# A change to a kernel

A Trainium2 kernel in raw Bass. Each change is traced through the code before it is run; then its result is given, and at the end why.

## The inputs

From the reference program:

~~~python
kernel_name = 'mk_recurrent_d1_jaxref_r4_9e49bf'
~~~

The reference program's inputs, by name, type and shape:

~~~text
L0_attn_hidden_states: float32 [4, 512, 512]
L0_attn_slope_rate: float32 [16, 1, 1]
L0_attn_w_qkv: float32 [6144, 512]
L0_attn_w_gate: float32 [2048, 512]
L0_attn_w_out: float32 [512, 2048]
L0_attn_norm_w: float32 [2048]
L0_ffn_router_weight: float32 [64, 512]
L0_ffn_router_bias: float32 [64]
L0_ffn_expert_bias: float32 [64, 512]
~~~

## The kernel

This version passes the check below. Parts that the changes do not touch are left out, as marked.

~~~python
from contextlib import ExitStack
import numpy as np
import concourse.bass as bass
from concourse import mybir
ALU = mybir.AluOpType
ACT = mybir.ActivationFunctionType
F32 = mybir.dt.float32
F32R = mybir.dt.float32r
AX = mybir.AxisListType.X
P = 128
B, N, H = 4, 512, 512
NH, HD = 16, 128
KT = H // P
PAIRS = NH // 2
E = 64
# ... lines 16 to 21 stand in the diff
QK = (QK0, QK1)
CW = (512, 384, 256, 128)
CP = (0, 512, 896, 1152)
CS = (0, 512, 1024, 1280)
class Lane:
    def __init__(self, sem):
        self.sem, self.count, self.queue, self.known = sem, 0, [], {}
    def wait_list(self, after):
        need = {}
        for ev in after:
            lane, v, _ = ev
            if self.known.get(lane, 0) >= v:
                continue
            if any(o is not ev and o[2].get(lane, 0) >= v and (o[0], o[1]) != (lane, v) for o in after):
                continue
            need[lane] = max(need.get(lane, 0), v)
        for lane, v, known in after:
            for k, kv in known.items():
                if self.known.get(k, 0) < kv:
                    self.known[k] = kv
            if self.known.get(lane, 0) < v:
                self.known[lane] = v
        return [(lane.sem, v) for lane, v in need.items()]
    def do(self, make, *after, mark=True):
        self.queue.append((self.wait_list([a for a in after if a]), make, (self.sem, 1) if mark else None))
        if not mark:
            return None
        self.count += 1
        known = dict(self.known)
        known[self] = self.count
        return (self, self.count, known)
    def dma(self, port, out, in_, *after):
        def make(eng):
            return eng.dma_start(out, in_)
        self.queue.append((self.wait_list([a for a in after if a]), make, (port.sem, 16)))
        port.count += 16
        known = dict(self.known)
        known[port] = port.count
        return (port, port.count, known)
# ... lines 61 to 69 left out
        self.sem, self.count = sem, 0
class Ring:
    def __init__(self, n):
        self.free = [(i, ()) for i in range(n)]
    def take(self):
        return self.free.pop(0)
    def give(self, i, *evs):
        self.free.append((i, evs))
def build(nc, x, w, slope, norm_w, rw, rb, eb, ident_in, steps_in, out):
    gscr = nc.dram_tensor("gscr", (B * N, H), F32, kind="Internal").ap()
    dscr = nc.dram_tensor("dscr", (NH, P + N), F32, kind="Internal").ap()
    dtab = nc.dram_tensor("dtab", (NH, P, N), F32, kind="Internal").ap()
    with ExitStack() as ctx:
        def sb(name, shape, dt=F32):
            return ctx.enter_context(nc.sbuf_tensor(name, shape, dt))
        def sem(name):
            return ctx.enter_context(nc.semaphore(name))
        xh, xl = sb("xh", [P, 3, KT, N], F32R), sb("xl", [P, 3, KT, N], F32R)
        wh, wl = sb("wh", [P, 5, 1024], F32R), sb("wl", [P, 5, 1024], F32R)
        vh, vl = sb("vh", [P, 6, 256], F32R), sb("vl", [P, 6, 256], F32R)
        qh, ql = sb("qh", [P, N], F32R), sb("ql", [P, N], F32R)
# ... lines 91 to 97 stand in the diff
        T = sb("T", [P, 4, N])
        D = sb("D", [P, 2, 2, N])
        sg = sb("sg", [P, 2, N])
        yacc = sb("yacc", [P, 2, 4, H])
        ss = sb("ss", [P, 2, N])
        sq = sb("sq", [P, 2, N])
        xs = sb("xs", [P, NX, H])
        lg = sb("lg", [P, 4, E])
        ex = sb("ex", [P, 4, E])
        en = sb("en", [P, 4, E])
        rest = sb("rest", [P, E])
        wt = sb("wt", [P, E])
        ident = sb("ident", [P, P])
        ebase = sb("ebase", [P, E])
        mhalf = sb("mhalf", [P, 4])
        ones = sb("ones", [P, 1])
        dexp = sb("dexp", [P, E])
        dval = sb("dval", [P, E])
# ... lines 116 to 122 stand in the diff
        rstd = sb("rstd", [P, 16])
        mx = sb("mx", [P, 4])
        top = sb("top", [P, TOP])
        es = sb("es", [P, 4])
        s8 = sb("s8", [P, 1])
        ra = sb("ra", [P, 16, 2])
        vo = sb("vo", [P, 2, 4])
        ro = sb("ro", [P, 2, 4])
        psR = ctx.enter_context(nc.psum_tensor("psR", [P, 4, 512], F32))
        psS = ctx.enter_context(nc.psum_tensor("psS", [P, 1536], F32))
        psO = ctx.enter_context(nc.psum_tensor("psO", [P, 512], F32))
        pe, act, dve, pool = (Lane(sem(n)) for n in ("pe_done", "act_done", "dve_done", "pool_done"))
        sp = Lane(None)
        xs_port = [Port(sem(f"xs{i}")) for i in range(NX)]
        raw_port = [Port(sem(f"raw{i}")) for i in range(2)]
        d_port = [Port(sem(f"d{i}")) for i in range(2)]
        y_port = [[Port(sem(f"y{i}_{t}")) for t in range(4)] for i in range(2)]
        dscr_port = Port(sem("dscr_w"))
        def once(name, dst, src, *after):
            return sp.dma(Port(sem(name)), dst, src, *after)
        ring = Ring(4)
        tring = Ring(4)
        xring = Ring(NX)
        rring = Ring(2)
        sqring = Ring(2)
        def f32(ap):
# ... lines 149 to 207 stand in the diff
            src = bass.AP(tensor=dscr.tensor, offset=2 * p0 * (P + N) + P,
                          ap=[[P + N, 2 * (p1 - p0)], [-1, P], [1, N]])
            ev = once(f"dtab{p0}", dtab[2 * p0:2 * p1], src, *dscr_ev)
            for p in range(p0, p1):
# ... lines 212 to 217 stand in the diff
            bank, free = ring.take()
            ws = [slice(off + k * P, off + (k + 1) * P) for k in range(KT)]
# ... lines 220 to 226 stand in the diff
        def settle():
            while owed:
                owed.pop(0)()
        def silu(bank, ev, hi_ap, lo_ap, done):
            t, free = tring.take()
            e = act.do(lambda a: a.activation(T[:, t, :], psR[:, bank, :], ACT.Sigmoid), ev, *free)
            e = dve.do(lambda v: v.tensor_mul(T[:, t, :], psR[:, bank, :], T[:, t, :]), e)
            ring.give(bank, e)
            settle()
            def split():
                hi = act.do(lambda a: a.activation(hi_ap, T[:, t, :], ACT.Copy), e)
                ready[done] = lo = dve.do(lambda v: v.tensor_sub(lo_ap, T[:, t, :], f32(hi_ap)), hi)
                tring.give(t, lo)
            owed.append(split)
        ready = {}
        def vslot(s, t):
            return (s % 2) * 2 + t if t < 2 else 2 + t
        def values(s, t0, slot):
            bank, free = ring.take()
            for j in range(2):
                tk = slice((t0 + j) * P, (t0 + j + 1) * P)
                wv = [slice(k * 256, k * 256 + 256) for k in range(KT)]
# ... lines 249 to 256 stand in the diff
                 vl[:, i:i + 2, :].rearrange("p t n -> p (t n)"), ("v", s, t0 // 2))
        s_free = [None]
        def scores(qk_ready):
            evs = []
            for c in range(4):
                ks, o = slice(c * P, (c + 1) * P), psS[:, CS[c]:CS[c] + CW[c]]
                ops = [(kh[:, ks], qh[:, c * P:]), (kh[:, ks], ql[:, c * P:]), (kl[:, ks], qh[:, c * P:])]
                evs.append(group(o, ops, (qk_ready, s_free[0]) if c == 0 else ()))
            return [evs[0], evs[1], evs[3], evs[3]]
        def decayed(evs, wi, hh):
            done, pend = [None] * 4, None
            def finish(c, t, e):
                o = slice(CP[c], CP[c] + CW[c])
                e = act.do(lambda a: a.activation(ph[:, o], T[:, t, :CW[c]], ACT.Copy), e)
                e = dve.do(lambda v: v.tensor_sub(pl[:, o], T[:, t, :CW[c]], f32(ph[:, o])), e)
                tring.give(t, e)
                done[c] = e
            def decay(c, t, free):
                return dve.do(lambda v: v.tensor_mul(T[:, t, :CW[c]], psS[:, CS[c]:CS[c] + CW[c]],
                                                     D[:, wi % 2, hh, :CW[c]]), evs[c], d_ready[wi], *free)
            for c in range(4):
                t, free = tring.take()
                e = decay(c, t, free)
                settle()
                if pend:
                    finish(*pend)
                pend = (c, t, e)
            s_free[0] = d_used[wi] = e
            finish(*pend)
            return done
        o_free, sg_free, ss_ev = [()], {}, {}
        def mix(s, hh, p_ready):
            for c in range(4):
                i, hs = vslot(s, c), slice(hh * P, hh * P + P)
                o, ps = psO[:, c * P:], slice(CP[c], CP[c] + CW[c])
                ops = [(vh[:, i, hs], ph[:, ps]), (vl[:, i, hs], ph[:, ps]), (vh[:, i, hs], pl[:, ps])]
                for j, (l, r) in enumerate(ops):
                    ev = pe.do(mm(o, l, r, c == 0 and j == 0, c == 3 and j == 2),
                               *((p_ready[c], ready[("v", s, c // 2)]) if j == 0 else ()),
                               *(o_free[0] if c == 0 and j == 0 else ()), mark=c == 3 and j == 2)
            return ev
        def gated(u, s, hh, head, ev, sig, first):
            t, free = tring.take()
            z = dve.do(lambda v: v.scalar_tensor_tensor(T[:, t, :], psO[:, :], nw[:, head:head + 1],
# ... lines 301 to 315 stand in the diff
            else:
                a = pool.do(lambda g: g.tensor_add(ss[:, y, :], ss[:, y, :], sq[:, j, :]), q, ss_ev.get(y))
            ss_ev[y] = a
            sqring.give(j, a)
        def gate(u, slot, hh):
            bank, ev = project(slot, GG, hh * 512)
            e = act.do(lambda a: a.activation(sg[:, u % 2, :], psR[:, bank, :], ACT.Sigmoid), ev, sg_free.get(u - 2))
            ring.give(bank, e)
            return e
        y_ev = {}
        def rms(y):
            for t in range(4):
                ev = pe.do(mm(psO[:, t:t + 1], ss[:, y, t * P:(t + 1) * P], ones[:, :], True, True),
                           *((ss_ev[y], ones_ev) + o_free[0] if t == 0 else ()), mark=t == 3)
            ss_ev[y] = ev
            e = dve.do(lambda v: v.tensor_scalar(vo[:, y, :], psO[:, 0:4], 1.0 / (NH * HD), RMS_EPS,
                                                 ALU.mult, ALU.add), ev)
            o_free[0] = (e,)
            rms_ev[y] = pool.do(lambda g: g.tensor_tensor(ro[:, y, :], vo[:, y, :], mhalf[:, :], ALU.pow),
                                e, mhalf_ev)
        rms_ev, held = {}, {}
        def out_tile(bank, t, heads, after):
            tk = slice(t * P, (t + 1) * P)
            for hh in heads:
                wo = slice(hh * 512, hh * 512 + 512)
                ops = [(zh[:, hh, tk], wh[:, OO, wo]), (zh[:, hh, tk], wl[:, OO, wo]), (zl[:, hh, tk], wh[:, OO, wo])]
                for j, (l, r) in enumerate(ops):
                    ev = pe.do(mm(psR[:, bank, :], l, r, hh == 0 and j == 0, hh == 1 and j == 2),
                               *(after if hh == heads[0] and j == 0 else ()), mark=j == 2)
            w_used[OO] = ev
            return ev
        def add_tile(y, t, bank, ev, first):
            acc = yacc[:, y, t, :]
            if first:
                e = dve.do(lambda v: v.tensor_copy(acc, psR[:, bank, :]), ev, y_ev.get((y, t)))
            else:
                e = dve.do(lambda v: v.tensor_add(acc, psR[:, bank, :], acc), ev, y_ev.get((y, t)))
            ring.give(bank, e)
            y_ev[(y, t)] = e
# ... lines 355 to 365 stand in the diff
                held[tt] = raw[:, i, 0:512], raw[:, i, 512:1024], (ld,), lambda e: rring.give(i, e)
            else:
                i, ldx = load_x(tt)
                j, free = xring.take()
                ldg = sp.dma(xs_port[j], xs[:, j, :], gscr[rows, :], g_ev[tt], *free)
                def give(e):
                    xring.give(i, e)
                    xring.give(j, e)
                held[tt] = xs[:, i, :], xs[:, j, :], (ldx, ldg), give
        def finish_tile(y, tt):
            t = tt % 4
            acc = yacc[:, y, t, :]
            xt, gt, landed, give = held.pop(tt)
            e = dve.do(lambda v: v.scalar_tensor_tensor(acc, acc, ro[:, y, t:t + 1], gt, ALU.mult, ALU.mult),
                       y_ev[(y, t)], rms_ev[y], *landed)
# ... lines 381 to 421 stand in the diff
            b, k = divmod(tt, 4)
            prev = rt.get("top_done")
            e = dve.do(lambda v: v.max(top[:, :], lg[:, k, :]), ex_ev[b], prev)
            e = dve.do(lambda v: v.match_replace(rest[:, :], top[:, :], lg[:, k, :], TAKEN), e)
            wv = dve.do(lambda v: v.scalar_tensor_tensor(wt[:, :], rest[:, :], TAKEN / 2, ex[:, k, :],
                                                         ALU.is_lt, ALU.mult), e)
            hi = act.do(lambda a: a.activation(whl[:, 0:E], wt[:, :], ACT.Copy), wv, rt.get("whl_free"))
            e = dve.do(lambda v: v.tensor_reduce(s8[:, :], wt[:, :], AX, ALU.add), wv)
            e = dve.do(lambda v: v.tensor_mul(ra[:, tt, 0:1], s8[:, :], ra[:, tt, 1:2]), e, rt["sums"])
            lo = dve.do(lambda v: v.tensor_sub(whl[:, E:2 * E], wt[:, :], f32(whl[:, 0:E])), hi)
            rt["top_done"] = rt["whl"] = lo
        def router_turn(tt):
            bank, free = ring.take()
            ev = pe.do(lambda p: p.transpose(psR[:, bank, 0:P], f32(whl[:, :]), ident[:, :]), rt["whl"], *free)
            rt["whl_free"] = ev
            e = act.do(lambda a: a.activation(wT[:, :], psR[:, bank, 0:P], ACT.Copy), ev, rt.get("wT_free"))
            ring.give(bank, e)
            rt["wT"] = e
        def router_out(tt, i, ld):
            bank, free = ring.take()
            ev = group(psR[:, bank, :], [(wT[:, :], eh[:, :]), (wT[:, :], el[:, :])], (rt["wT"], e_ready) + free)
            rt["wT_free"] = ev
            nx = normalise(tt, i, ld)
            t, tfree = tring.take()
            e = dve.do(lambda v: v.tensor_scalar(T[:, t, :], xs[:, i, :], ra[:, tt, 0:1], None, ALU.mult), nx, *tfree)
            e = dve.do(lambda v: v.scalar_tensor_tensor(T[:, t, :], psR[:, bank, :], ra[:, tt, 1:2], T[:, t, :],
                                                        ALU.mult, ALU.add), e, ev)
            ring.give(bank, e)
            sg_e = act.do(lambda a: a.activation(xs[:, i, :], T[:, t, :], ACT.Sigmoid), e)
            e = dve.do(lambda v: v.tensor_mul(xs[:, i, :], xs[:, i, :], T[:, t, :]), sg_e)
            tring.give(t, e)
            g_ev[tt] = sp.dma(xs_port[i], gscr[tt * P:(tt + 1) * P, :], xs[:, i, :], e)
            xring.give(i, g_ev[tt])
# ... lines 455 to 462 stand in the diff
        sl_ev = once("slope_in", sl[:, :], bass.AP(tensor=slope.tensor, offset=0, ap=[[1, NH], [0, 8], [1, 1]]))
# ... lines 464 to 497 stand in the diff
        wi_of = [s // 2 if s < 16 else (s - 2) // 2 for s in range(S)]
        xslot = {0: 0, 1: 1, 2: 2, 3: 0}
        pend = {}
        def later(u, fn):
            pend.setdefault(u, []).append(fn)
        def prep_tile(tt, u, slot):
            later(u - 2.5, lambda: held.__setitem__(tt, load_x(tt)))
            later(u - 2, lambda: stat(tt, *held[tt]))
            later(u - 1, lambda: held.__setitem__(tt, (held[tt][0], normalise(tt, *held[tt]))))
            later(u, lambda: xpose(tt, *held[tt], slot, x_used.get(slot)))
        def router(b, u):
            slot = xslot[b]
            later(u, lambda: router_logits(b, slot))
            later(u + 1, lambda: router_shift(b))
            later(u + 2, lambda: router_exp(b))
            for t in range(4):
                tt, v = b * 4 + t, u + 3 + 2 * t
                later(v, lambda tt=tt: router_top(tt))
                later(v + 0.5, lambda tt=tt: held.__setitem__(tt, load_x(tt)))
                later(v + 1.2, lambda tt=tt: router_turn(tt))
                later(v + 1, lambda tt=tt: router_out(tt, *held[tt]))
        router(0, 4)
        router(1, 14)
# ... lines 521 to 535 stand in the diff
            i, free = xring.take()
            held["r"] = i, sp.dma(xs_port[i], xs[:, i, 0:KT * E], rw, *free)
            j, free = xring.take()
            ld = sp.dma(xs_port[j], xs[0:E, j, :], eb, *free)
            held["e"] = j, sp.dma(xs_port[j], xs[E:P, j, :], eb, ld)
        def split_router():
# ... lines 542 to 549 stand in the diff
            e_ready = dve.do(lambda v: v.tensor_sub(el[:, :], xs[:, j, :], f32(eh[:, :])), hi)
            xring.give(j, e_ready)
        r_ready = e_ready = None
        later(1.5, load_router)
        later(3, split_router)
        def hook(u):
            for fn in pend.pop(u, ()):
                fn()
        p_ready = None
        sig = {}
        def finish_head(u):
            s, hh = divmod(u, 2)
            p, b = order[s]
            ev = mix(s, hh, p_ready)
            gated(u, s, hh, 2 * p + hh, ev, sig[u], p == (0 if s < 16 else PAIRS - 1) and hh == 0)
        for s in range(S):
            p, b = order[s]
            slot, wi = xslot[b], wi_of[s]
            new_pair = s > 0 and wi_of[s - 1] != wi
            last_of_pair = s + 1 < S and wi_of[s + 1] != wi
# ... lines 570 to 608 stand in the diff
                if hh == 0 and s > 0:
                    first, last = (0, PAIRS - 1) if s - 1 < 16 else (PAIRS - 1, 0)
                    project_out((s - 1) % 2, order[s - 1][0] == first)
                    if order[s - 1][0] == last:
                        rms((s - 1) % 2)
                if last_of_pair and hh == 0:
                    split_piece(wi + 1, VV)
                hook(u)
                hook(u + 0.5)
        y, b = (S - 1) % 2, order[S - 1][1]
# ... lines 619 to 636 stand in the diff
            @block.tensor
            def _(e):
                pe.play(e)
            @block.scalar
            def _(e):
                act.play(e)
            @block.vector
            def _(e):
                dve.play(e)
            @block.gpsimd
            def _(e):
                pool.play(e)
            @block.sync
            def _(e):
                sp.play(e)
                for port in xs_port + [dscr_port]:
                    e.wait_ge(port.sem, port.count)
                for lane, v, _ in ends:
                    e.wait_ge(lane.sem, v)
def kernel(L0_attn_hidden_states, L0_attn_slope_rate, L0_attn_w_qkv, L0_attn_w_gate, L0_attn_w_out, L0_attn_norm_w,
# ... lines 657 to 661 left out
    wq = as_np(L0_attn_w_qkv).reshape(PAIRS, 2, 3, HD, KT, P)
    wg = as_np(L0_attn_w_gate).reshape(PAIRS, 2, HD, KT, P)
    wo = as_np(L0_attn_w_out).reshape(H, PAIRS, 2, HD)
    w = np.empty((PAIRS, 5, P, 1024), wq.dtype)
    for i, piece in enumerate(QK):
        w[:, piece, :, 0:512] = wq[:, i, 1].transpose(0, 3, 2, 1).reshape(PAIRS, P, 512)
        w[:, piece, :, 512:1024] = wq[:, i, 0].transpose(0, 3, 2, 1).reshape(PAIRS, P, 512)
    w[:, VV] = wq[:, :, 2].transpose(0, 4, 3, 1, 2).reshape(PAIRS, P, 1024)
    w[:, GG] = wg.transpose(0, 4, 1, 3, 2).reshape(PAIRS, P, 1024)
    w[:, OO] = wo.transpose(1, 3, 2, 0).reshape(PAIRS, P, 1024)
    arrays = {
        "x": as_np(L0_attn_hidden_states).reshape(B * N, H),
# ... lines 674 to 689 left out
~~~

## The check

Each version is built for the chip and then run in the instruction-level simulator with its race detector on. The run must end, and the outputs must be finite and agree with the reference within bounds. A version can fail by a data race, a semaphore race, a deadlock, NaN or inf, wrong values, a read of memory that it has not written, or a refusal by the build. The simulator fills memory that was never written with NaN and refuses most reads of bytes that still belong to an earlier tile. The race detector takes semaphore waits and drains, with what follows from them, as order. Queue order serves between TensorE's matmuls and transposes, except in the row-tile case below; on another engine it does not order a compute instruction's write after an earlier compute instruction's read, whatever the distance. It also counts as data races, when nothing orders them, two engines on one PSUM bank and 32-partition quadrant, reads included; two matmuls from different row tiles of one tiling mode into one bank and quadrant; and two Pool instructions in which different Q7 cores both read or both write the same 16 partitions, the cores being counted from each operand's start partition. A wait on an engine's compute instruction covers its earlier compute instructions. Most reads of SBUF or PSUM bytes last written under another tensor's name are refused, padding included.

## Change 1, to the kernel above

~~~diff
--- before.py
+++ after.py
@@ -16,6 +16,7 @@
 TOP = 8
 NX = 6
 TAKEN = -3e38
+WARM = 3
 LN_EPS = 1e-5
 RMS_EPS = 1e-6
 QK0, VV, QK1, GG, OO = range(5)
@@ -91,7 +92,7 @@
         kh, kl = sb("kh", [P, N], F32R), sb("kl", [P, N], F32R)
         ph, pl = sb("ph", [P, 1280], F32R), sb("pl", [P, 1280], F32R)
         zh, zl = sb("zh", [P, 2, N], F32R), sb("zl", [P, 2, N], F32R)
-        rh, rl = sb("rh", [P, KT, E], F32R), sb("rl", [P, KT, E], F32R)
+        rhl = sb("rhl", [P, KT, 2 * E], F32R)
         eh, el = sb("eh", [P, H], F32R), sb("el", [P, H], F32R)
         whl, wT = sb("whl", [P, 2 * E], F32R), sb("wT", [P, P], F32R)
         raw = sb("raw", [P, 2, 1024])
@@ -116,7 +117,7 @@
         dzero = sb("dzero", [NH, P])
         sl = sb("sl", [P, 1])
         nw = sb("nw", [P, NH])
-        rbias = sb("rbias", [E, 1])
+        rbias = sb("rbias", [P, 1])
         st = sb("st", [P, 4, 6])
         mv = sb("mv", [P, 16, 2])
         ve = sb("ve", [P, 16])
@@ -149,59 +150,73 @@
             return ap.bitcast(F32)
         def mm(o, l, r, start, stop):
             return lambda e: e.matmul(o, l, r, start=start, stop=stop)
-        def group(o, ops, after):
+        def group(o, ops, after, then={}):
             for i, (l, r) in enumerate(ops):
-                ev = pe.do(mm(o, l, r, i == 0, i == len(ops) - 1), *(after if i == 0 else ()),
+                ev = pe.do(mm(o, l, r, i == 0, i == len(ops) - 1), *(after if i == 0 else ()), *then.get(i, ()),
                            mark=i == len(ops) - 1)
             return ev
         ln_ev = {}
         def load_x(tt):
             i, free = xring.take()
             return i, sp.dma(xs_port[i], xs[:, i, :], x[tt * P:(tt + 1) * P, :], *free)
-        def stat(tt, i, ld):
-            e = dve.do(lambda v: v.bn_stats(st[:, tt % 4, :], xs[:, i, :]), ld)
+        def moments(tt, i, ld):
+            return dve.do(lambda v: v.bn_stats(st[:, tt % 4, :], xs[:, i, :]), ld)
+        def spread(tt, e):
             e = dve.do(lambda v: v.bn_aggr(mv[:, tt, :], st[:, tt % 4, :]), e)
             e = dve.do(lambda v: v.tensor_scalar(ve[:, tt:tt + 1], mv[:, tt, 1:2], LN_EPS, None, ALU.add), e)
             ln_ev[tt] = pool.do(lambda g: g.tensor_tensor(rstd[:, tt:tt + 1], ve[:, tt:tt + 1], mhalf[:, 0:1],
                                                           ALU.pow), e, mhalf_ev)
+        def stat(tt, i, ld):
+            spread(tt, moments(tt, i, ld))
         def normalise(tt, i, ld):
             return dve.do(lambda v: v.tensor_scalar(xs[:, i, :], xs[:, i, :], mv[:, tt, 0:1], rstd[:, tt:tt + 1],
                                                     ALU.subtract, ALU.mult), ld, ln_ev[tt])
-        x_ready, x_used = {}, {}
-        def xpose(tt, i, nx, slot, prev_use=None):
-            t = tt % 4
-            bank, free = ring.take()
+        x_ready, x_hi, x_used = {}, {}, {}
+        def turn(i, nx, in_psO=False):
+            bank, free = (None, o_free[0]) if in_psO else ring.take()
+            dst = psO if in_psO else psR[:, bank, :]
             for k in range(KT):
-                ev = pe.do(lambda e, k=k: e.transpose(psR[:, bank, k * P:(k + 1) * P], xs[:, i, k * P:(k + 1) * P],
+                ev = pe.do(lambda e, k=k: e.transpose(dst[:, k * P:(k + 1) * P], xs[:, i, k * P:(k + 1) * P],
                                                       ident[:, :]), *((nx, ident_ev) + free if k == 0 else ()),
                            mark=k == KT - 1)
             xring.give(i, ev)
-            src = psR[:, bank, :].rearrange("p (k t) -> p k t", k=KT)
+            return bank, ev
+        def place(tt, bank, ev, slot, prev_use=None):
+            t = tt % 4
+            src = (psO[:, :] if bank is None else psR[:, bank, :]).rearrange("p (k t) -> p k t", k=KT)
             dh, dl = xh[:, slot, :, t * P:(t + 1) * P], xl[:, slot, :, t * P:(t + 1) * P]
             hi = act.do(lambda a: a.activation(dh, src, ACT.Copy), ev, prev_use)
             lo = dve.do(lambda v: v.tensor_sub(dl, src, f32(dh)), hi)
-            ring.give(bank, lo)
-            x_ready[slot] = lo
+            if bank is None:
+                o_free[0] = (lo,)
+            else:
+                ring.give(bank, lo)
+            x_ready[slot] = x_ready[(slot, t)] = lo
+            x_hi[(slot, t)] = hi
+        def xpose(tt, i, nx, slot, prev_use=None):
+            place(tt, *turn(i, nx), slot, prev_use)
         seq = list(range(PAIRS)) + list(range(PAIRS - 2, -1, -1))
-        to_load = [(0, p) for p in (QK0, VV, GG, QK1, OO)]
+        to_load = [(0, p) for p in (VV, QK0, GG, QK1, OO)]
         to_load += [(wi, p) for wi in range(1, len(seq)) for p in (VV, QK0, GG, QK1, OO)]
-        w_ready, w_used, loaded = {}, {}, {}
+        w_ready, w_hi, w_used, loaded = {}, {}, {}, {}
         def load_piece():
             if to_load:
                 wi, piece = to_load.pop(0)
                 i, free = rring.take()
                 loaded[(wi, piece)] = i, sp.dma(raw_port[i], raw[:, i, :], w[seq[wi], piece], *free)
+        def split_half(wi, piece, c):
+            i, ld = loaded[(wi, piece)]
+            cs = slice(c * 512, c * 512 + 512)
+            w_hi[(piece, c)] = hi = act.do(lambda e: e.activation(wh[:, piece, cs], raw[:, i, cs], ACT.Copy),
+                                           ld, w_used.get(piece))
+            w_ready[(piece, c)] = lo = dve.do(
+                lambda e: e.tensor_sub(wl[:, piece, cs], raw[:, i, cs], f32(wh[:, piece, cs])), hi)
+            if c == 1:
+                rring.give(i, lo)
+                load_piece()
         def split_piece(wi, piece):
-            i, ld = loaded.pop((wi, piece))
-            def half(a, b):
-                hi = act.do(lambda e: e.activation(wh[:, piece, a:b], raw[:, i, a:b], ACT.Copy),
-                            ld, w_used.get(piece))
-                return dve.do(lambda e: e.tensor_sub(wl[:, piece, a:b], raw[:, i, a:b], f32(wh[:, piece, a:b])), hi)
-            half(0, 512)
-            lo = half(512, 1024)
-            w_ready[piece] = lo
-            rring.give(i, lo)
-            load_piece()
+            split_half(wi, piece, 0)
+            split_half(wi, piece, 1)
         d_ready, d_used = {}, {}
         dtab_ev = {}
         def shift_decay(p0, p1):
@@ -212,6 +227,10 @@
                 dtab_ev[p] = ev
         def load_decay(wi):
             p = seq[wi]
+            if wi == 0:
+                src = bass.AP(tensor=dscr.tensor, offset=2 * p * (P + N) + P, ap=[[-1, P], [P + N, 2], [1, N]])
+                d_ready[wi] = sp.dma(d_port[0], D[:, 0, :, :], src, *dscr_ev)
+                return
             d_ready[wi] = sp.dma(d_port[wi % 2], D[:, wi % 2, :, :],
                                  dtab[2 * p:2 * p + 2].rearrange("h j t -> j h t"), d_used.get(wi - 2), dtab_ev[p])
         def project(slot, piece, off):
@@ -220,7 +239,7 @@
             ops = [(wh[:, piece, ws[k]], xh[:, slot, k, :]) for k in range(KT)]
             ops += [(wh[:, piece, ws[k]], xl[:, slot, k, :]) for k in range(KT)]
             ops += [(wl[:, piece, ws[k]], xh[:, slot, k, :]) for k in range(KT)]
-            ev = group(psR[:, bank, :], ops, (x_ready[slot], w_ready[piece]) + free)
+            ev = group(psR[:, bank, :], ops, (x_ready[slot], w_ready[(piece, off // 512)]) + free)
             w_used[piece] = x_used[slot] = ev
             return bank, ev
         owed = []
@@ -249,8 +268,12 @@
                 ops = [(xh[:, slot, k, tk], wh[:, VV, wv[k]]) for k in range(KT)]
                 ops += [(xh[:, slot, k, tk], wl[:, VV, wv[k]]) for k in range(KT)]
                 ops += [(xl[:, slot, k, tk], wh[:, VV, wv[k]]) for k in range(KT)]
-                ev = group(psR[:, bank, j * 256:j * 256 + 256], ops,
-                           (x_ready[slot], w_ready[VV]) + free if j == 0 else ())
+                if s == 0 and t0 == j == 0:
+                    then = {0: (x_hi[(slot, 0)], w_hi[(VV, 0)]), 2: (w_hi[(VV, 1)],),
+                            4: (w_ready[(VV, 1)],), 8: (x_ready[(slot, 0)],)}
+                else:
+                    then = {0: (x_ready[(slot, t0 + j)], w_ready[(VV, 1)])}
+                ev = group(psR[:, bank, j * 256:j * 256 + 256], ops, free if j == 0 else (), then)
             w_used[VV] = x_used[slot] = ev
             i = vslot(s, t0)
             silu(bank, ev, vh[:, i:i + 2, :].rearrange("p t n -> p (t n)"),
@@ -301,15 +324,18 @@
                                                         sg[:, u % 2, :], ALU.mult, ALU.mult),
                        ev, sig, nw_ev, *free)
             sg_free[u] = z
-            settle()
-            j, qfree = sqring.take()
-            q = act.do(lambda a: a.activation(sq[:, j, :], psO[:, :], ACT.Square), z, *qfree)
-            o_free[0] = (z, q)
             def split():
                 hi = act.do(lambda a: a.activation(zh[:, hh, :], T[:, t, :], ACT.Copy), z)
                 ready["z"] = lo = dve.do(lambda v: v.tensor_sub(zl[:, hh, :], T[:, t, :], f32(zh[:, hh, :])), hi)
                 tring.give(t, lo)
-            owed.append(split)
+            settle()
+            if u == 2 * S - 1:
+                split()
+            else:
+                owed.append(split)
+            j, qfree = sqring.take()
+            q = act.do(lambda a: a.activation(sq[:, j, :], psO[:, :], ACT.Square), z, *qfree)
+            o_free[0] = (z, q)
             y = s % 2
             if first:
                 a = pool.do(lambda g: g.tensor_copy(ss[:, y, :], sq[:, j, :]), q, ss_ev.get(y))
@@ -355,11 +381,16 @@
         def project_out(y, first):
             for t in range(4):
                 bank, free = ring.take()
-                ev = out_tile(bank, t, (0, 1), (ready["z"], w_ready[OO]) + free)
+                ev = out_tile(bank, t, (0, 1), (ready["z"], w_ready[(OO, 1)]) + free)
                 add_tile(y, t, bank, ev, first)
-        def fetch(tt, late=False):
+        def fetch(tt, where=xs):
             rows = slice(tt * P, (tt + 1) * P)
-            if late:
+            if where is D:
+                i, used = len(seq) % 2, d_used[len(seq) - 2]
+                sp.dma(d_port[i], D[:, i, 0, :], x[rows, :], used)
+                ld = sp.dma(d_port[i], D[:, i, 1, :], gscr[rows, :], g_ev[tt], used)
+                held[tt] = D[:, i, 0, :], D[:, i, 1, :], (ld,), lambda e: None
+            elif where is raw:
                 i, free = rring.take()
                 ld = sp.dma(raw_port[i], raw[:, i, 0:512], x[rows, :], *free)
                 ld = sp.dma(raw_port[i], raw[:, i, 512:1024], gscr[rows, :], g_ev[tt], *free)
@@ -381,41 +412,54 @@
             e = dve.do(lambda v: v.tensor_add(acc, acc, xt), e)
             give(e)
             y_ev[(y, t)] = sp.dma(y_port[y][t], out[tt * P:(tt + 1) * P, :], acc, e)
+        def scale_tile(y, tt, bank, ev):
+            acc = yacc[:, y, tt % 4, :]
+            xt, gt, landed, give = held[tt]
+            e = dve.do(lambda v: v.tensor_mul(acc, psR[:, bank, :], gt), ev, *landed)
+            ring.give(bank, e)
+            y_ev[(y, tt % 4)] = e
+        def finish_scaled_tile(y, tt):
+            t = tt % 4
+            acc = yacc[:, y, t, :]
+            xt, gt, landed, give = held.pop(tt)
+            e = dve.do(lambda v: v.scalar_tensor_tensor(acc, acc, ro[:, y, t:t + 1], xt, ALU.mult, ALU.add),
+                       y_ev[(y, t)], rms_ev[y])
+            y_ev[(y, t)] = sp.dma(y_port[y][t], out[tt * P:(tt + 1) * P, :], acc, e)
         lg_ev, ex_ev, g_ev, rt = {}, {}, {}, {}
         def router_logits(b, slot):
             bank, free = ring.take()
-            ops = [(rh[:, k, :], xh[:, slot, k, :]) for k in range(KT)]
-            ops += [(rh[:, k, :], xl[:, slot, k, :]) for k in range(KT)]
-            ops += [(rl[:, k, :], xh[:, slot, k, :]) for k in range(KT)]
-            ev = group(psR[:E, bank, :], ops, (x_ready[slot], r_ready) + free)
+            ops = [(rhl[:, k, :], xh[:, slot, k, :]) for k in range(KT)]
+            ops += [(rhl[:, k, :], xl[:, slot, k, :]) for k in range(KT)]
+            ev = group(psR[:, bank, :], ops, (x_ready[slot], r_ready) + free)
             x_used[slot] = ev
             t, tfree = xring.take()
-            e = act.do(lambda a: a.activation(xs[:E, t, :], psR[:E, bank, :], ACT.Identity, bias=rbias[:, :]),
-                       ev, rbias_ev, *tfree)
+            e = act.do(lambda a: a.activation(xs[:, t, :], psR[:, bank, :], ACT.Identity, bias=rbias[:, :]),
+                       ev, rbias_ev, rzero_ev, *tfree)
             ring.give(bank, e)
             rt["logits"] = t, e
         def router_shift(b):
             t, e = rt["logits"]
             bank2, free = ring.take()
             for k in range(4):
-                ev = pe.do(lambda p, k=k: p.transpose(psR[:, bank2, k * E:(k + 1) * E], xs[:E, t, k * P:(k + 1) * P],
-                                                      ident[:E, :E]), *((e,) + free if k == 0 else ()), mark=k == 3)
+                ev = pe.do(lambda p, k=k: p.transpose(psR[:, bank2, k * P:(k + 1) * P], xs[:, t, k * P:(k + 1) * P],
+                                                      ident[:, :]), *((e,) + free if k == 0 else ()), mark=k == 3)
             xring.give(t, ev)
-            src = psR[:, bank2, 0:4 * E].rearrange("p (t e) -> p t e", t=4)
-            e = dve.do(lambda v: v.tensor_reduce(mx[:, :], src, AX, ALU.max), ev, rt.get("mx"))
+            src = psR[:, bank2, :].rearrange("p (t e) -> p t e", t=4)
+            e = act.do(lambda a: a.activation(en[:, :, :], src[:, :, E:2 * E], ACT.Copy), ev, rt.get("en_free"))
+            e = dve.do(lambda v: v.tensor_add(lg[:, :, :], src[:, :, 0:E], en[:, :, :]), e, rt.get("top_done"))
+            ring.give(bank2, e)
+            e = dve.do(lambda v: v.tensor_reduce(mx[:, :], lg[:, :, :], AX, ALU.max), e, rt.get("mx"))
             for k in range(4):
-                e2 = dve.do(lambda v, k=k: v.tensor_scalar(lg[:, k, :], psR[:, bank2, k * E:(k + 1) * E],
-                                                           mx[:, k:k + 1], None, ALU.subtract),
-                            e, rt.get("top_done"))
+                e2 = dve.do(lambda v, k=k: v.tensor_scalar(lg[:, k, :], lg[:, k, :], mx[:, k:k + 1], None,
+                                                           ALU.subtract), e)
             rt["mx"] = e2
-            ring.give(bank2, e2)
             lg_ev[b] = e2
         def router_exp(b):
             prev = rt.get("top_done")
             e1 = act.do(lambda a: a.activation(ex[:, :, :], lg[:, :, :], ACT.Sigmoid), lg_ev[b], prev)
             e2 = act.do(lambda a: a.activation(en[:, :, :], lg[:, :, :], ACT.Sigmoid, scale=-1.0), lg_ev[b], prev)
             e = dve.do(lambda v: v.reciprocal(en[:, :, :], en[:, :, :]), e2)
-            ex_ev[b] = e = dve.do(lambda v: v.tensor_mul(ex[:, :, :], ex[:, :, :], en[:, :, :]), e, e1)
+            ex_ev[b] = rt["en_free"] = e = dve.do(lambda v: v.tensor_mul(ex[:, :, :], ex[:, :, :], en[:, :, :]), e, e1)
             e = dve.do(lambda v: v.tensor_reduce(es[:, :], ex[:, :, :], AX, ALU.add), e, prev)
             rt["sums"] = dve.do(lambda v: v.reciprocal(ra[:, 4 * b:4 * b + 4, 1], es[:, :]), e)
         def router_top(tt):
@@ -455,8 +499,9 @@
         mhalf_ev = pool.do(lambda g: g.memset(mhalf[:, :], -0.5))
         ebase_ev = pool.do(lambda g: g.memset(ebase[:, :], float(np.e)))
         ones_ev = pool.do(lambda g: g.memset(ones[:, :], 1.0))
+        rzero_ev = pool.do(lambda g: g.memset(rbias[E:P, :], 0.0))
         z_ev = pool.do(lambda g: g.memset(dzero[:, :], 0.0))
-        act.do(lambda a: a.activation(T[:, 0, 0:1], ones[:, :], ACT.Sigmoid), ones_ev)
+        act.do(lambda a: a.activation(es[:, 0:1], ones[:, :], ACT.Sigmoid), ones_ev)
         first_x = [load_x(t) for t in range(4)]
         ident_ev = once("ident_in", ident[:, :], ident_in)
         load_piece()
@@ -464,34 +509,43 @@
         dexp_ev = once("steps_in", dexp[:, :], steps_in)
         load_piece()
         nw_ev = once("nw_in", nw[:, :], norm_w)
-        rbias_ev = once("rb_in", rbias[:, :], rb)
+        rbias_ev = once("rb_in", rbias[0:E, :], rb)
         second_x = [load_x(4 + t) for t in range(2)]
+        idle, _ = tring.take()
+        e = dve.do(lambda v: v.memset(T[:, idle, :], 0.0))
+        for i in range(WARM):
+            ev = pe.do(mm(psS[:, 0:512], T[:, idle, 0:P], T[:, idle, :], True, True), e)
+        tring.give(idle, ev)
+        m = [moments(t, *first_x[t]) for t in range(2)]
+        normal, turned = [], []
         for t in range(4):
-            stat(t, *first_x[t])
-        normal = [normalise(t, *first_x[t]) for t in range(4)]
+            spread(t, m[t])
+            if t < 2:
+                m.append(moments(t + 2, *first_x[t + 2]))
+            if t > 0:
+                normal.append(normalise(t - 1, *first_x[t - 1]))
+                turned.append(turn(first_x[t - 1][0], normal[t - 1]))
+        normal.append(normalise(3, *first_x[3]))
+        turned.append(turn(first_x[3][0], normal[3], True))
+        split_half(0, VV, 0)
+        second_x += [load_x(6 + t) for t in range(2)]
+        split_half(0, VV, 1)
+        place(0, *turned[0], 0)
+        place(1, *turned[1], 0)
+        place(2, *turned[2], 0)
+        place(3, *turned[3], 0)
         split_piece(0, QK0)
-        for t in range(4):
-            xpose(t, first_x[t][0], normal[t], 0)
-        second_x += [load_x(6 + t) for t in range(2)]
         e = pool.do(lambda g: g.tensor_scalar(dexp[:, :], dexp[:, :], sl[:, :], None, ALU.mult), sl_ev, dexp_ev)
-        def decay_powers(c0, c1):
-            for i in range(c0, c1, 8):
-                ev = pool.do(lambda g, i=i: g.tensor_tensor(dval[:, i:i + 8], ebase[:, i:i + 8], dexp[:, i:i + 8],
-                                                            ALU.pow), e, ebase_ev)
-            return ev
-        decay_powers(0, 40)
-        split_piece(0, VV)
-        for t in range(4):
+        dval_ev = pool.do(lambda g: g.tensor_tensor(dval[:, :], ebase[:, :], dexp[:, :], ALU.pow), e, ebase_ev)
+        for t in range(2):
             stat(4 + t, *second_x[t])
-        normal = [normalise(4 + t, *second_x[t]) for t in range(4)]
+        split_piece(0, GG)
         dscr_ev = (
             sp.dma(dscr_port, bass.AP(tensor=dscr.tensor, offset=0, ap=[[P + N, NH], [1, P]]), dzero[:, :], z_ev),
             sp.dma(dscr_port, bass.AP(tensor=dscr.tensor, offset=P, ap=[[P + N, NH], [E, 8], [1, E]]), dval[:, :],
-                   decay_powers(40, E)),
+                   dval_ev),
         )
-        shift_decay(0, 1)
         load_decay(0)
-        split_piece(0, GG)
         order = [(p, b) for p in range(PAIRS) for b in (0, 1)]
         order += [(p, b) for p in range(PAIRS - 1, -1, -1) for b in (2, 3)]
         S = len(order)
@@ -521,15 +575,15 @@
         for t in range(4):
             prep_tile(8 + t, 19 + 2 * t, 2)
             prep_tile(12 + t, (30, 30, 31, 32)[t], 0)
-        def finish(u, tt, after, late=False):
-            later(u + 0.5, lambda: fetch(tt, late))
+        def finish(u, tt, after, where=xs):
+            later(u + 0.5, lambda: fetch(tt, where))
             if after:
                 later(after, lambda: finish_tile(tt // 4 % 2, tt))
         for t in range(4):
             finish(30 + t // 2, t, 31 + t // 2)
             finish(32 + t // 2, 4 + t, 33 + t // 2)
-            finish(61 + t // 2, 8 + t, (62.9, 63)[t // 2], t > 1)
-            finish(62 if t == 0 else 63, 12 + t, None, t == 3)
+            finish(61, 8 + t, (62.9, 62.9, 63, None)[t], raw if t == 3 else xs)
+            finish((61, 61, 62.4, 62.4)[t], 12 + t, None, (raw, D, xs, xs)[t])
         router(2, 34)
         router(3, 44)
         def load_router():
@@ -542,8 +596,8 @@
             nonlocal r_ready, e_ready
             i, ld = held.pop("r")
             src = xs[:, i, 0:KT * E].rearrange("p (k e) -> p k e", k=KT)
-            hi = act.do(lambda a: a.activation(rh[:, :, :], src, ACT.Copy), ld)
-            r_ready = dve.do(lambda v: v.tensor_sub(rl[:, :, :], src, f32(rh[:, :, :])), hi)
+            hi = act.do(lambda a: a.activation(rhl[:, :, 0:E], src, ACT.Copy), ld)
+            r_ready = dve.do(lambda v: v.tensor_sub(rhl[:, :, E:2 * E], src, f32(rhl[:, :, 0:E])), hi)
             xring.give(i, r_ready)
             j, ld = held.pop("e")
             hi = act.do(lambda a: a.activation(eh[:, :], xs[:, j, :], ACT.Copy), ld)
@@ -570,39 +624,53 @@
             for hh in range(2):
                 u = 2 * s + hh
                 hook(u - 0.1)
+                if u == 0:
+                    values(0, 0, slot)
+                    values(0, 2, slot)
                 bank, ev = project(slot, QK[hh], 0)
                 silu(bank, ev, kh[:, :], kl[:, :], "k")
+                if u == 0:
+                    stat(6, *second_x[2])
                 bank, ev = project(slot, QK[hh], 512)
                 silu(bank, ev, qh[:, :], ql[:, :], "q")
+                if u == 1:
+                    sig[u] = gate(u, slot, hh)
+                    for t in range(2):
+                        xpose(4 + t, second_x[t][0], normal[t], 1)
                 if u > 0:
                     finish_head(u - 1)
+                if u == 1:
+                    for t in range(2, 4):
+                        xpose(4 + t, second_x[t][0], normal[t], 1)
                 if new_pair and hh == 0:
                     split_piece(wi, GG)
                 if last_of_pair and hh == 1:
                     split_piece(wi + 1, QK0)
                 hook(u + 0.2)
                 if s == 0 and hh == 0:
-                    values(0, 0, slot)
-                    values(0, 2, slot)
+                    settle()
+                    sig[u] = gate(u, slot, hh)
+                    stat(7, *second_x[3])
+                    split_piece(0, QK1)
                 elif hh == 0:
                     values(s, 2, slot)
                 elif s + 1 < S:
                     values(s + 1, 0, xslot[order[s + 1][1]])
-                if s == 0 and hh == 0:
-                    for t in range(4):
-                        xpose(4 + t, second_x[t][0], normal[t], 1)
-                    split_piece(0, QK1)
                 if u == 2 * S - 1:
                     sig[u] = gate(u, slot, hh)
+                    settle()
                 evs = scores(ready["q"])
+                if u == 0:
+                    normal = [normalise(4 + t, *second_x[t]) for t in range(4)]
                 p_ready = decayed(evs, wi, hh)
-                if u < 2 * S - 1:
+                if 1 < u < 2 * S - 1:
                     sig[u] = gate(u, slot, hh)
                 if new_pair:
                     split_piece(wi, (QK1, OO)[hh])
+                if s == 0 and hh == 1:
+                    split_piece(0, OO)
                 if s == 0 and hh == 0:
-                    split_piece(0, OO)
-                    shift_decay(1, PAIRS)
+                    shift_decay(0, PAIRS)
                 if s == 0 and hh == 0 or new_pair and hh == 1:
                     if wi + 1 < len(seq):
                         load_decay(wi + 1)
@@ -619,18 +687,18 @@
         settle()
         tiles = [ring.take() for t in range(4)]
         for t, (bank, free) in enumerate(tiles):
-            out_tile(bank, t, (0,), (ready["z"], w_ready[OO]) + free)
+            out_tile(bank, t, (0,), (ready["z"], w_ready[(OO, 1)]) + free)
         finish_head(2 * S - 1)
-        settle()
-        evs = []
+        finish_tile((S - 2) % 2, order[S - 2][1] * 4 + 3)
         for t, (bank, _) in enumerate(tiles):
-            evs.append(out_tile(bank, t, (1,), (ready["z"],)))
-            if t == 1:
+            pe.do(mm(psR[:, bank, :], ident[:, :], yacc[:, y, t, :], False, False), y_ev[(y, t)], mark=False)
+        for t, (bank, _) in enumerate(tiles):
+            ev = out_tile(bank, t, (1,), (ready["z"],))
+            scale_tile(y, b * 4 + t, bank, ev)
+            if t == 0:
                 rms(y)
         for t in range(4):
-            add_tile(y, t, tiles[t][0], evs[t], False)
-        for t in range(4):
-            finish_tile(y, b * 4 + t)
+            finish_scaled_tile(y, b * 4 + t)
         assert not pend
         ends = [y_ev[(y, t)] for y in range(2) for t in range(4)]
         with nc.Block() as block:
~~~

### Trace

1. Hunks in order.
- `WARM = 3`.
- `rh`/`rl` merge into `rhl`; `rbias` grows to 128 partitions.
- `group` gains mid-group waits through `then`.
- `stat` splits into `moments`/`spread`; `xpose` splits into `turn`/`place`, which may use `psO`.
- Weight readiness is kept per half, and VV is loaded first.
- `load_decay(0)` reads `dscr` directly.
- `project` and `values` take finer waits.
- `gated` splits z early at u=63.
- `fetch` may use `raw` or `D`; `scale_tile` and `finish_scaled_tile` are new.
- The router logits use 128 rows.
- The setup adds a Pool memset of `rbias[E:P, :]` and warm matmuls into `psS`, and moves the output of the dummy sigmoid to `es`.
- The prologue, the unit-0/1 order and the tail are reordered, and `rhl` is filled in two halves.

2. Space: `rhl` is 4·128 floats, equal to the two old buffers. `rbias` stays 4 bytes a partition. PSUM stays at 4+3+1 banks.

3. Does the first V group read a half before it is written? Ops 0 and 1 read `wh` columns 0:512 after `w_hi[(VV, 0)]`. Ops 2 and 3 read 512:1024 after `w_hi[(VV, 1)]`. Ops 4 to 7 read `wl` after `w_ready[(VV, 1)]`, a DVE event later than half 0. Ops 8 to 11 read `xl` of tile 0 after `x_ready[(slot, 0)]`. For j=1, entry 0 waits on tile 1. Each key exists, because both `split_half` calls for VV and all four `place` calls precede unit 0. This closes.

4. Raw slots: loads go VV, QK0, then GG, QK1, OO, one after each `c == 1`. Splits go VV, QK0, GG, QK1 (u=0), OO (u=1), then VV of wi=1 at u=2. `project_out` first needs `w_ready[(OO, 1)]` at u=2, one unit after it is set. The orders agree.

5. Prologue rings: turns 0 to 2 take psR banks 0, 1, 2; turn 3 takes `psO` with `o_free[0] = ()`. `place` sets `o_free[0] = (lo,)`, where lo follows hi, so the first `mix` waits for both readers. The xs slots 0 and 1 are reloaded with `*free`, the transpose event. `st` slot 0 is rewritten for tile 4 after `bn_aggr` of tile 0, whose completion the following `tensor_scalar` waited on; the write is ordered.

6. Warm matmuls: `T[:, idle, :]` is written by the memset and the matmul waits on `e`. `tring.give(idle, ev)` guards reuse. `psS` is rewritten only by TensorE before anyone reads it. The sigmoid into `es` precedes, on ACT, the events DVE waits on before it writes `es`. No fault there.

7. Unit 0: q is owed after its `silu`; `settle()` before `gate` sets `ready["q"]` before `scores`. At u=1 `gated` settles it. At u=63 it is settled in `finish_head(62)`, and the added `settle()` flushes z. `normal` for tiles 4 to 7 is made at u=0 and read at u=1, before `values(1, 0, ...)`.

8. Decay: the first load has AP `[[-1, P], [P + N, 2], [1, N]]` at offset 128, so its lowest address is 1, and it waits on both `dscr_ev`. `shift_decay(0, PAIRS)` runs before `load_decay(1)`, and wi=14 (p=0) finds `dtab_ev[0]`.

9. Router: rows 0 to 63 hold rh·x plus bias, rows 64 to 127 hold rl·x plus zero. The transposes place them 64 columns apart, and `tensor_add` sums them with one PSUM input. ACT writes `en` after `en_free`; DVE reads the same bank only after ACT's event. `lg` is rewritten after `top_done`, and ACT's earlier reads of it were waited on by `reciprocal`. The values are right.

10. Tail: at 61.5 tiles 8, 9, 10 take six xs slots, 11 and 12 take both raw slots (OO was split at u=61), and 13 takes `D` slot 15 % 2 = 1 after `d_used[13]`. 62.4 + 0.5 and 63 − 0.1 both round to the double of 62.9. The list there runs finish 8, finish 9, fetch 14, fetch 15, so four slots come back before four are taken. `finish_tile(0, 11)` matches `order[30] = (0, 2)`. Each bank gets head 0, then ident·yacc with start False, then head 1. `scale_tile` writes `acc` after the last matmul of that bank. (sum·g)·r + x equals the old result.

11. The Pool memsets: `ones_ev = pool.do(... memset(ones[:, :], 1.0))`, then `rzero_ev = pool.do(lambda g: g.memset(rbias[E:P, :], 0.0))`, then `dzero`. None names an event, so no wait separates them. Which cores serve `rbias[64:128]`? The check counts cores from the operand's start partition, so core 0 writes partitions 64 to 79, core 1 writes 80 to 95, core 2 writes 96 to 111 and core 3 writes 112 to 127. The `ones` memset starts at 0, so cores 4 to 7 write those same groups. The Trainium skill's GPSIMD reference says consecutive Pool instructions are no barrier between Q7 cores: each core goes on as soon as its own share is done. Core 0 can therefore start on partition 64 while core 4 is still in `ones`.

12. Do the different bytes rescue this? `ones` and `rbias` do not overlap, and by bytes alone there is no hazard. The check's rule names the 16 partitions and includes read against read, which suggests it covers shared access rather than overlapping data. Read literally, the pair is a race. `ebase` and `mhalf`, also unwaited full-height memsets, meet it too. The lines of `play` are left out; the `do` queue shows no own-lane wait.

13. Does another Pool operand start off partition 0? `dzero` starts at 0, and the `ss`, `ro`, `rstd`, `dexp` and `dval` operands all start at 0. The `rbias` memset is the only shifted one, and it is new.

14. Weighing: slots, values, DMA waits and the tail all close. What remains is the unwaited Pool memset at start partition 64 beside full-height memsets, met at the very start on every schedule. The forecast is a data race, with doubt only over whether the rule also demands shared bytes.

Verdict before the run: it fails with a data race (chance of passing: 39 in 100).

### Result

The version was refused by the build.

~~~text
ValueError: I-12329: neuron-cc cannot compile the DMA traced at kernel.py:56. Its source access pattern on dscr is [[-1, 128], [640, 2], [1, 512]] ([step, count] in elements, after Bass reshaped it to match the other side), starting at element 128. Dim 0 has a step of -1, and only a later dim may step backwards through DRAM. Issue one DMA for each step of dim 0, or copy in forward order and reorder afterwards (a matmul with a flipped identity reverses the partitions of finite values).
  line 756, in kernel: r = _run(nc, [arrays], core_ids=[0])
~~~

## Trying a fix

The message refuses the source of the direct read that change 1 added to `load_decay(0)`: on `dscr`, `[[-1, 128], [640, 2], [1, 512]]` from element 128. Recounted, 640 is `P + N`, and the offset is `2 * 0 * 640 + 128`. The partition dim of `D` must lead, so the backward step of `j` became dim 0. Step 8 checked only addresses and waits. `shift_decay` walks the same data as heads, then `[-1, P]`, then `[1, N]`, which keeps the backward step in a later dim. A repair must put pair 0 through `dtab` before its load; splitting by head would keep -1 in front. No other printed DMA leads backwards. Separately, steps 11 and 12 name the shifted Pool memset of `rbias[E:P, :]`; starting it at partition 0 removes that hazard, provided the `rb` load waits.

~~~diff
--- before.py
+++ after.py
@@ -228,8 +228,4 @@
         def load_decay(wi):
             p = seq[wi]
-            if wi == 0:
-                src = bass.AP(tensor=dscr.tensor, offset=2 * p * (P + N) + P, ap=[[-1, P], [P + N, 2], [1, N]])
-                d_ready[wi] = sp.dma(d_port[0], D[:, 0, :, :], src, *dscr_ev)
-                return
             d_ready[wi] = sp.dma(d_port[wi % 2], D[:, wi % 2, :, :],
                                  dtab[2 * p:2 * p + 2].rearrange("h j t -> j h t"), d_used.get(wi - 2), dtab_ev[p])
@@ -500,5 +496,5 @@
         ebase_ev = pool.do(lambda g: g.memset(ebase[:, :], float(np.e)))
         ones_ev = pool.do(lambda g: g.memset(ones[:, :], 1.0))
-        rzero_ev = pool.do(lambda g: g.memset(rbias[E:P, :], 0.0))
+        rzero_ev = pool.do(lambda g: g.memset(rbias[:, :], 0.0))
         z_ev = pool.do(lambda g: g.memset(dzero[:, :], 0.0))
         act.do(lambda a: a.activation(es[:, 0:1], ones[:, :], ACT.Sigmoid), ones_ev)
@@ -510,5 +506,5 @@
         load_piece()
         nw_ev = once("nw_in", nw[:, :], norm_w)
-        rbias_ev = once("rb_in", rbias[0:E, :], rb)
+        rbias_ev = once("rb_in", rbias[0:E, :], rb, rzero_ev)
         second_x = [load_x(4 + t) for t in range(2)]
         idle, _ = tring.take()
@@ -546,4 +542,5 @@
                    dval_ev),
         )
+        shift_decay(0, 1)
         load_decay(0)
         order = [(p, b) for p in range(PAIRS) for b in (0, 1)]
@@ -671,5 +668,5 @@
                     split_piece(0, OO)
                 if s == 0 and hh == 0:
-                    shift_decay(0, PAIRS)
+                    shift_decay(1, PAIRS)
                 if s == 0 and hh == 0 or new_pair and hh == 1:
                     if wi + 1 < len(seq):
~~~

Pair 0 returns to the access patterns of the passing version: `dtab0` waits for both `dscr` writes, `load_decay(0)` waits for `dtab0`, and pairs 1 to 7 follow. One semaphore more is needed, the same decay count as before. The full `rbias` memset now uses the same core split as `ones`, and the `rb` load waits on it, which Pool reaches without needing SP. The remaining risk is a fault in the reordered prologue or tail that the refusal hid. Chance of passing: 82 in 100.

The patched version passed the check.

The pass confirms that, with pair 0 read from `dtab`, the build accepts every DMA and the reordered prologue and tail hold; the patched version was not run on a chip. The patch cures the refusal and gives up only the direct read of `dscr`. Staging pair 0 through `dtab` is one repair and not a necessary one, as the text before the run had it: the message also offers one DMA for each step of dim 0, or a forward copy that is reordered afterwards. The `rbias` hunks were not tested alone, so the Pool hazard is not proven. Their wait orders the `rb` load after the memset, so `rzero_ev` in `router_logits` is now redundant.

## Why change 1 failed

The deciding rule comes from the message: a DRAM source pattern may step backwards in a later dim, but not in dim 0. Bounds and waits play no part in it. Before the change, the backward walk led with a forward step over heads and wrote to DRAM, which has no partition dim to match; the load into `D` then read `dtab` forwards and waited on `dtab_ev[0]`.

On a chip. The build refuses this version, so no program exists and nothing reaches a chip.

The trace in hindsight. Step 8 went wrong. It checked the lowest address and the `dscr_ev` waits, and did not ask whether the pattern was a legal DMA source. The printed `shift_decay` kept its -1 in dim 1 and staged the result through `dtab`. That difference was visible before the run and deserved a question, although the rule itself came only with the message.

Steps 11 to 13 found a second fault, by the check's stated rule, that no run reached: `memset(rbias[E:P, :], 0.0)` puts cores 0 to 3 on partitions that cores 4 to 7 write in the unwaited `ones` memset. This rests on the left-out lines of `play` adding no wait between them. The patched version does not have it, since its memset covers `rbias[:, :]` from partition 0. Step 12's doubt about shared bytes was needless: the rule names partitions. Its `ebase` and `mhalf` start at 0 and conflict only with the shifted memset, not with each other. Step 14 also ranked a simulator race first without clearing the build.

To carry over. When a DMA reads DRAM through a hand-built access pattern, write out its [step, count] list with numbers, in the dim order that matches the other side, and check that dim 0 does not step backwards, as well as checking bounds and waits.
